# A change to a kernel

A Trainium2 kernel in raw Bass. Each change is traced through the code before it is run; then its result is given, and at the end why.

## The inputs

From the reference program:

~~~python
kernel_name = 'mk_flamingo_gated_d1_seqx_r4_b3d528'
~~~

The reference program's inputs, by name, type and shape:

~~~text
x: float32 [4, 512, 256]
ctx_1024: float32 [4, 512, 256]
g_xattn: float32 [1]
g_ffn: float32 [1]
L0_xattn_W_kv: float32 [256, 512]
L0_xattn_W_q: float32 [256, 256]
L0_xattn_W_proj: float32 [256, 256]
L0_xattn_b_proj: float32 [256]
L0_ffn_gate_w: float32 [8, 256]
L0_ffn_w_up: float32 [8, 768, 256]
L0_ffn_w_down: float32 [8, 256, 384]
L0_ffn_sg_gate: float32 [384, 256]
L0_ffn_sg_up: float32 [384, 256]
L0_ffn_sg_down: float32 [256, 384]
~~~

## The kernel

This version passes the check below. Parts that the changes do not touch are left out, as marked.

~~~python
from contextlib import ExitStack
import concourse.bass as bass
import numpy as np
from concourse import mybir
P = 128
F32, BF16, I32, U32 = mybir.dt.float32, mybir.dt.bfloat16, mybir.dt.int32, mybir.dt.uint32
ALU = mybir.AluOpType
ACT = mybir.ActivationFunctionType
AX = mybir.AxisListType
B, T, D = 4, 512, 256
N = B * T
NT = N // P
TB = T // P
DC = D // P
H, HD = 16, 16
HG = 4
NG = H // HG
UNITS = B * NG
VW = 32
E, HALF, FFN = 8, 384, 768
FC = HALF // P
TOPK = 2
MAX_BLOCKS = (TOPK * N + E * (P - 1)) // P
EPS = 1e-5
K_RUNS = ((0, 1, 2), (0,), (0, 1))
Q_RUNS = ((0, 1), (0, 1, 2), (0,))
PROJECT_AT = (0, 2, 4, 6, 12, 14)
assert 2 * len(PROJECT_AT) == NT - TB
QK_ORDER = [(a, b) for b in range(B) for a in (1, 0)]
OUTS = 2 * (H // 4) + 1
K_PARTS, Q_PARTS = sum(K_RUNS, ()), sum(Q_RUNS, ())
assert sorted(zip(K_PARTS, Q_PARTS)) == [(i, j) for i in range(3) for j in range(3 - i)]
KROWS = len(K_PARTS) * HD
MROWS = 3
LOADS = len(K_RUNS) + len(Q_RUNS) + 1
def build(nc, x, ctxT, g_xattn, g_ffn, w_kv, w_q, w_proj, b_proj, gateT, w_upT, w_downT, out):
    qk_parts = nc.dram_tensor("qk_parts", (2, B, NG, 3, HD * HG, T), BF16, kind="Internal").ap()
    v_rows = nc.dram_tensor("v_rows", (B, P, TB, H * VW), F32, kind="Internal").ap()
    x_slots = nc.dram_tensor("x_slots", (MAX_BLOCKS * P, D), F32, kind="Internal").ap()
    y_slots = nc.dram_tensor("y_slots", (MAX_BLOCKS * P, D), F32, kind="Internal").ap()
    x_dram = x.rearrange("b (t p) d -> p (b t) d", p=P)
    out_dram = out.rearrange("b (t p) d -> p (b t) d", p=P)
    with ExitStack() as ctx:
        def sb(name, shape, dt=F32):
            return ctx.enter_context(nc.sbuf_tensor(name, shape, dt))
        def sem(name):
            return ctx.enter_context(nc.semaphore(name))
        x_sb = sb("x_sb", [P, NT, D])
        rows = sb("rows", [P, NT, D])
        xnT = sb("xnT", [P, DC, N])
        ctx_region = sb("ctx_region", [P, DC * N])
        ctx_sb = ctx_region[:, :].rearrange("p (c n) -> p c n", c=DC)
        probs = ctx_region[:, :].rearrange("p (s n) -> p s n", n=T)
        up_region = sb("up_region", [P, (E + 1) * DC * FFN])
        w_up = up_region[:, :].rearrange("p (e c f) -> p e c f", e=E + 1, c=DC)
        dn_region = sb("dn_region", [P, (E + 1) * FC * D])
        w_dn = dn_region[:, :].rearrange("p (e f n) -> p e f n", e=E + 1, f=FC)
        part_words = B * 2 * 3 * DC * T // 2
        parts = up_region[:, 0:part_words].bitcast(BF16).rearrange("p (b a j c n) -> p b a j c n", b=B, a=2, j=3, c=DC)
        resid = dn_region[:, 0:2 * DC * T].rearrange("p (a c n) -> p a c n", a=2, c=DC)
        v_sb = dn_region[:, 2 * DC * T:2 * DC * T + 2 * TB * H * VW].rearrange(
            "p (s k h w) -> p s k h w", s=2, k=TB, h=H)
        unit_words = 2 * 4 * HG * T // 2 + 4 * TB * HG * VW
        unit_region = sb("unit_region", [P, unit_words])
        k_unit = unit_region[:, 0:4 * HG * T // 2].bitcast(BF16).rearrange("p (s h n) -> p s h n", s=4, h=HG)
        q_unit = unit_region[:, 4 * HG * T // 2:4 * HG * T].bitcast(BF16).rearrange(
            "p (s h n) -> p s h n", s=4, h=HG)
        v_unit = unit_region[:, 4 * HG * T:unit_words].rearrange("p (s k c) -> p s k c", s=4, k=TB)
        attnT = xnT[:, :, N - T:N - T + 2 * P].rearrange("p c (s n) -> p s c n", s=2)
        used = [0]
        def work(words, pattern, **sizes):
            a = used[0]
            used[0] += words
            assert used[0] <= unit_words
            return unit_region[:, a:a + words].rearrange(pattern, **sizes)
        sh_gate = work(FC * T, "p (f n) -> p f n", f=FC)
        sh_hT = work(FC * T, "p (f n) -> p f n", f=FC)
        blk_x = work(2 * D, "p (s d) -> p s d", s=2)
        blk_xT = work(2 * D, "p (s c n) -> p s c n", s=2, c=DC)
        blk_gate = work(HALF, "p f -> p f")
        blk_h = work(HALF, "p f -> p f")
        blk_hT = work(HALF, "p (f n) -> p f n", f=FC)
        blk_y = work(2 * D, "p (s d) -> p s d", s=2)
        logits = work(NT * E, "p (t e) -> p t e", t=NT)
# ... lines 85 to 88 left out
        GB = 3
        got = work(GB * 2 * D, "p (s k d) -> p s k d", s=GB, k=2)
        wq_sb = sb("wq_sb", [P, DC, D])
        wkv_sb = sb("wkv_sb", [P, DC, 2 * D])
        wp_sb = sb("wp_sb", [P, DC, D])
        gate_sb = sb("gate_sb", [P, DC, E])
        bias_sb = sb("bias_sb", [P, D])
        gates = sb("gates", [P, 2])
        tanh_g = sb("tanh_g", [P, 2])
        eps_sb = sb("eps_sb", [P, 1])
        ident = sb("ident", [P, P])
        stats = sb("stats", [P, NT, 6])
        mean_var = sb("mean_var", [P, NT, 2])
# ... lines 102 to 111 left out
        before = sb("before", [P, P], BF16)
# ... lines 113 to 127 left out
        block_e = sb("block_e", [P, MAX_BLOCKS])
        block_ei = sb("block_ei", [P, MAX_BLOCKS], I32)
        slot_f = sb("slot_f", [P, 2, NT])
        slot_i = sb("slot_i", [P, 2, NT], I32)
        pexp = sb("pexp", [P, 2, NT])
        wsel = sb("wsel", [P, 2, NT])
        ps = [ctx.enter_context(nc.psum_tensor(f"ps{i}", [P, 4, 512], F32)) for i in range(2)]
        def bank(i, n=1):
            return ps[i // 4][:, i % 4, :] if n == 1 else ps[i // 4][:, i % 4:i % 4 + n, :]
        x_in = [sem(f"x_in{b}") for b in range(B)]
        ctx_in = [sem(f"ctx_in{b}") for b in range(B)]
        w_attn_in, wq_in = sem("w_attn_in"), sem("wq_in")
        small_in = sem("small_in")
        const_step = sem("const_step")
        ident_done = sem("ident_done")
        tanh_done = sem("tanh_done")
        bias_done = sem("bias_done")
        ones_rows = sem("ones_rows")
        v_ones = sem("v_ones")
# ... lines 147 to 152 left out
        rowsT_ps = sem("rowsT_ps")
        rowsT_sb = sem("rowsT_sb")
        k_ps, v_ps, q_ps = sem("k_ps"), sem("v_ps"), sem("q_ps")
        high_done = sem("high_done")
# ... lines 157 to 177 left out
        atT_ps, atT_sb = sem("atT_ps"), sem("atT_sb")
        proj_ps = sem("proj_ps")
        x1_done = sem("x1_done")
# ... lines 181 to 207 left out
        def _(sp):
            for b in range(B):
                if b == 0:
                    sp.dma_start(wkv_sb[:, :, :], w_kv.rearrange("(c p) n -> p c n", p=P)).then_inc(w_attn_in, 16)
                sp.dma_start(ctx_sb[:, :, b * T:(b + 1) * T],
                             ctxT.rearrange("(c p) n -> p c n", p=P)[:, :, b * T:(b + 1) * T]).then_inc(ctx_in[b], 16)
                sp.dma_start(x_sb[:, b * TB:(b + 1) * TB, :], x_dram[:, b * TB:(b + 1) * TB, :]).then_inc(x_in[b], 16)
                if b == 0:
                    sp.dma_start(wq_sb[:, :, :], w_q.rearrange("(c p) n -> p c n", p=P)).then_inc(wq_in, 16)
            def load_unit(b, g):
                for a, dst, runs in ((1, k_unit, K_RUNS), (0, q_unit, Q_RUNS)):
                    row = 0
                    for run in runs:
                        n = len(run)
                        src = qk_parts[a, bass.ds(b, 1), g, 0:n, :, :].rearrange("a j (d h) n -> (a j d) (h n)", h=HG)
                        to = dst[row:row + n * HD, g, :, :].rearrange("p h n -> p (h n)")
                        sp.dma_start(to, src).then_inc(unit_in[g], 16)
                        row += n * HD
                src = v_rows[bass.ds(b, 1), :, :, g * HG * VW:(g + 1) * HG * VW].rearrange("a p k c -> p (a k) c")
                sp.dma_start(v_unit[:, g, :, :], src).then_inc(unit_in[g], 16)
            for n, (a, b) in enumerate(QK_ORDER):
                sp.wait_ge(low_done, n + 1)
                for g in range(NG):
                    half = P // 2 * (g % 2)
                    sp.dma_start(qk_parts[a, b, g, :, :, :].rearrange("j r n -> r j n"),
                                 parts[half:half + P // 2, b, a, :, g // 2, :]).then_inc(qkv_out[b], 16)
                if a == 1:
                    sp.wait_ge(v_done, b + 1)
# ... lines 236 to 243 left out
            def send_max(u, g):
                sp.wait_ge(nm_split, u + 1)
                for j in range(MROWS):
                    dst = q_unit[KROWS + j:KROWS + j + 1, g, :, :].rearrange("a h (t n) -> a (h t) n", n=P)
                    sp.dma_start(dst, nm_parts[:, j, :]).then_inc(nm_in[g], 16)
# ... lines 249 to 256 left out
            def load_block(j, s):
                sp.dma_start(blk_x[:, s, :], x_slots[bass.ds(j * P, P), :]).then_inc(bx_in[s], 16)
            def store_block(j, s):
                sp.wait_ge(by_sb, j + 1)
                sp.dma_start(y_slots[bass.ds(j * P, P), :], blk_y[:, s, :]).then_inc(by_out[s], 16)
# ... lines 262 to 268 left out
            def sp_block(j, s, load):
                if load:
                    sp.wait_ge(bxT_ps, j + 3)
                    load_block(j + 4, s)
                store_block(j, s)
            sp_block(0, 0, True)
            PAIRS = (MAX_BLOCKS - 5) // 2
# ... lines 276 to 280 left out
            for t in range(NT):
                sp.wait_ge(added, t + 1)
                sp.dma_start(out_dram[:, t, :], x_sb[:, t, :]).then_inc(out_done, 16)
            sp.wait_ge(out_done, 16 * NT)
        @block.gpsimd
        def _(pool):
            nc.gpsimd.memset(ident[:, :], 0.0).then_inc(const_step, 1)
            pool.wait_ge(const_step, 1)
            nc.gpsimd.affine_select(out=ident[:, :], in_=ident[:, :], compare_op=ALU.not_equal, fill=1.0, base=0,
# ... lines 290 to 316 left out
            for t in range(NT):
                pool.wait_ge(rows_done, t // TB + 1)
                nc.gpsimd.tensor_tensor(x_sb[:, t, :], x_sb[:, t, :], bias_sb[:, :], ALU.add).then_inc(resid_base, 1)
            pool.wait_ge(resid_base, NT)
            def split_max(u):
# ... lines 322 to 337 left out
            for t in range(NT):
                for k in range(TOPK):
                    pool.indirect_dma_start(
                        out=x_slots[:, :], out_offset=bass.IndirectOffsetOnAxis(ap=slot_i[:, k, t:t + 1], axis=0),
                        in_=rows[:, t, :], in_offset=None).then_inc(scattered, 16)
            for s in range(2):
                pool.wait_ge(by_out[s], 16 * ((MAX_BLOCKS + 1 - s) // 2))
# ... lines 345 to 353 left out
        def _(act):
            act.dma_start(gates[:, 0:1], g_xattn.partition_broadcast(P)).then_inc(small_in, 16)
            act.dma_start(gates[:, 1:2], g_ffn.partition_broadcast(P)).then_inc(small_in, 16)
            act.dma_start(bias_sb[:, :], b_proj.partition_broadcast(P)).then_inc(small_in, 16)
            act.dma_start(wp_sb[:, :, :], w_proj.rearrange("(c p) n -> p c n", p=P)).then_inc(small_in, 16)
            act.dma_start(gate_sb[:, :, :], gateT.rearrange("(c p) n -> p c n", p=P)).then_inc(small_in, 16)
            act.wait_ge(small_in, 16 * 5)
            nc.scalar.activation(tanh_g[:, :], gates[:, :], ACT.Tanh).then_inc(tanh_done, 1)
            def std_of(b, n):
                act.wait_ge(var_done, n)
                nc.scalar.activation(std[:, b * TB:(b + 1) * TB], mean_var[:, b * TB:(b + 1) * TB, 1], ACT.Sqrt,
                                     bias=eps_sb[:, 0:1]).then_inc(std_done, 1)
            def mid_part(n):
                a, b = QK_ORDER[n]
                act.wait_ge(resid_done, n + 1)
                nc.scalar.copy(parts[:, b, a, 1, :, :], resid[:, a, :, :]).then_inc(mid_done, 1)
            for b in range(B):
                std_of(b, b + 1)
            for b in range(B):
                act.wait_ge(rowsT_ps, b + 1)
                nc.scalar.copy(xnT[:, :, b * T:(b + 1) * T], bank(0, 2)).then_inc(rowsT_sb, 1)
                act.wait_ge(k_ps, b + 1)
                nc.scalar.copy(parts[:, b, 1, 0, :, :], bank(4, 2)).then_inc(high_done, 1)
                if b >= 1:
                    mid_part(2 * b - 1)
# ... lines 379 to 390 left out
            def load_expert(e):
                act.dma_start(w_up[:, bass.ds(e, 1), :, :].rearrange("p a c f -> p (a c) f"),
                              w_upT[bass.ds(e, 1), :, :].rearrange("a (c p) f -> p (a c) f", p=P)).then_inc(w_ffn_in, 16)
                act.dma_start(w_dn[:, bass.ds(e, 1), :, :].rearrange("p a c n -> p (a c) n"),
                              w_downT[bass.ds(e, 1), :, :].rearrange("a (c p) n -> p (a c) n", p=P)
                              ).then_inc(w_ffn_in, 16)
            def copy_max(u):
                if not isinstance(u, int) or u >= 1:
                    act.wait_ge(nm_split, u)
                act.wait_ge(nmT_ps, u + 1)
                nc.scalar.copy(nmT[:, :], bank(7)[0:HG * TB, 0:P]).then_inc(nmT_sb, 1)
            def copy_out(u, s):
                act.wait_ge(pv_done, u * TB + TB)
                nc.scalar.copy(o_sb[:, s, :], bank(6)).then_inc(o_done, 1)
            def exp_slot(u, g, first=False, more_max=True):
                for k in range(TB * HG):
                    kt = k // HG
                    if k % HG == 0 and not (first and kt < 2):
                        act.wait_ge(pv_done, u * TB + kt - 1)
                    act.wait_ge(score_ps, u * TB * HG + k + 1)
                    nc.scalar.activation(probs[:, k % 8, :], bank(4 + k % 2), ACT.Exp).then_inc(exp_done, 1)
                    if k == 3 and not first:
                        copy_out(u - 1, (g + 1) % 2)
                    if k == 4 and more_max:
                        copy_max(u + 1)
            copy_max(0)
# ... lines 417 to 422 left out
                        load_expert(b * 3 + r - 1)
                    exp_slot(b * NG + r, r % NG)
            act.dma_start(x_slots.rearrange("(j p) d -> p j d", p=P),
                          zeros[:, :].unsqueeze(1).to_broadcast([P, MAX_BLOCKS, D])).then_inc(zero_out, 16)
            for u in range(UNITS - 3, UNITS):
                exp_slot(u, u % NG, more_max=u + 1 < UNITS)
            copy_out(UNITS - 1, (UNITS - 1) % 2)
            def copy_rowsT(b):
                act.wait_ge(rowsT_ps, B + b + 1)
                nc.scalar.copy(xnT[:, 0, b * T:(b + 1) * T], bank(2))
                nc.scalar.copy(xnT[:, 1, b * T:(b + 1) * T], bank(5)).then_inc(rowsT_sb, 1)
            for b in range(B):
                std_of(b, B + b + 1)
            for b in range(B):
                copy_rowsT(b)
            act.wait_ge(route, 3)
            nc.scalar.activation(pexp[:, 1, :], pexp[:, 0, :], ACT.Exp).then_inc(pexp_done, 1)
            def shared_silu(i, f):
                act.wait_ge(sh_up_ps, FC * i + f + 1)
                if not isinstance(i, int) or i >= 1:
                    act.wait_ge(sh_hid, FC * i + f - FC + 1)
                nc.scalar.activation(sh_gate[:, f, :], bank(f), ACT.Silu).then_inc(sh_silu, 1)
            for f in range(FC):
                shared_silu(0, f)
            with act.Fori(1, B - 1) as i:
                for f in range(FC):
                    shared_silu(i, f)
            def block_silu(j, first=False):
                act.wait_ge(bup_ps, 2 * j + 1)
                if not first:
                    act.wait_ge(bhid, j)
                nc.scalar.activation(blk_gate[:, :], blk_gu_bank(j, 0), ACT.Silu).then_inc(bsilu, 1)
            def blk_gu_bank(j, which):
                return bank(2 * par[0] + which)[:, 0:HALF]
            def block_hT(j, first=False):
                act.wait_ge(bhT_ps, j + 1)
                if not first:
                    act.wait_ge(by_ps, j)
                nc.scalar.copy(blk_hT[:, :, :], bank(5)[:, 0:HALF].rearrange("p (f n) -> p f n", f=FC)
                               ).then_inc(bhT_sb, 1)
            par = [0]
# ... lines 464 to 479 left out
        def _(dve):
            nc.vector.memset(eps_sb[:, :], EPS)
            dve.sem_inc(attn_rows, 1)
            def ln_stats(b, n):
                for t in range(b * TB, (b + 1) * TB):
                    last = nc.vector.bn_stats(stats[:, t, :], x_sb[:, t, :])
                last.then_inc(stat_done, 1)
                dve.wait_ge(stat_done, n)
                for t in range(b * TB, (b + 1) * TB):
                    last = nc.vector.bn_aggr(mean_var[:, t, :], stats[:, t, :])
                last.then_inc(var_done, 1)
            def ln_apply(b, n):
                dve.wait_ge(std_done, n)
                nc.vector.reciprocal(rstd[:, b * TB:(b + 1) * TB], std[:, b * TB:(b + 1) * TB]).then_inc(rstd_done, 1)
                dve.wait_ge(rstd_done, n)
                for t in range(b * TB, (b + 1) * TB):
                    last = nc.vector.tensor_scalar(rows[:, t, :], x_sb[:, t, :], mean_var[:, t, 0:1],
                                                   rstd[:, t:t + 1], ALU.subtract, ALU.mult)
                last.then_inc(rows_done, 1)
# ... lines 499 to 506 left out
            def low_part(i):
                a, b = QK_ORDER[i]
                dve.wait_ge(mid_done, i + 1)
                nc.vector.tensor_tensor(parts[:, b, a, 2, :, :], resid[:, a, :, :], parts[:, b, a, 1, :, :],
                                        ALU.subtract).then_inc(low_done, 1)
            for n, (a, b) in enumerate(QK_ORDER, 1):
# ... lines 513 to 522 left out
                if n == 2:
                    dve.wait_ge(ident_done, 1)
                    nc.vector.tensor_reduce(same_e[:, :], ident[:, :].rearrange("p (t e) -> p e t", e=E), AX.X,
                                            ALU.add).then_inc(route, 1)
                    dve.wait_ge(route, 1)
                    nc.vector.tensor_copy(same_e_bf[:, :], same_e[:, :])
# ... lines 529 to 531 left out
            def max_pair(w, p, s):
                dve.wait_ge(pair_ps, 8 * w + p + 1)
                nc.vector.tensor_reduce(neg_max[:, s, 2 * p:2 * p + 2], bank(2 * (p % 2), 2), AX.X, ALU.max,
                                        negate=True).then_inc(max_done, 1)
            def normalise(u, b, g):
                dve.wait_ge(oT_ps, u + 1)
                o4 = bank(7).rearrange("p (t h w) -> p t h w", t=TB, h=HG)
                nc.vector.reciprocal(rinv[:, :, :], o4[:, :, :, HD]).then_inc(rinv_done, 1)
                dve.wait_ge(rinv_done, u + 1)
                dst = rows[:, bass.ds(b * TB, TB), g * HG * HD:(g + 1) * HG * HD].rearrange(
                    "p t (h w) -> p t h w", h=HG)
                nc.vector.tensor_tensor(dst, o4[:, :, :, 0:HD],
                                        rinv[:, :, :].unsqueeze(3).to_broadcast([P, TB, HG, HD]), ALU.mult
                                        ).then_inc(attn_rows, 1)
            dve.wait_ge(const_step, 3)
# ... lines 547 to 551 left out
            def dve_slot(u, bu, gu, s, more_max):
                for p in range(8):
                    if more_max:
                        max_pair(u + 2, p, s)
                    if p == 6:
                        normalise(u - 1, bu, gu)
            with dve.Fori(0, B - 1) as b:
                for r in range(1, NG + 1):
                    dve_slot(b * NG + r, b, r - 1, r % 2, True)
            dve_slot(UNITS - 3, B - 1, NG - 4, (UNITS - 3) % 2, True)
            def residual(t):
                if t == 1:
                    dve.wait_ge(resid_base, NT)
                if t >= 1:
                    q = t - 1
                    out_bank = bank(3 if q % 2 else (2 if q < NT - TB else 4))[:, 0:D]
                    dve.wait_ge(proj_ps, q + 1)
                    nc.vector.scalar_tensor_tensor(x_sb[:, q, :], out_bank, tanh_g[:, 0:1], x_sb[:, q, :],
                                                   ALU.mult, ALU.add).then_inc(x1_done, 1)
                if t < NT:
                    dve.wait_ge(atT_ps, t + 1)
                    if t >= 2:
                        dve.wait_ge(proj_ps, t - 1)
                    nc.vector.tensor_copy(attnT[:, t % 2, :, :], bank(t % 2)[:, 0:D].rearrange("p (c n) -> p c n", c=DC)
                                          ).then_inc(atT_sb, 1)
            for i, u in enumerate((UNITS - 2, UNITS - 1)):
                for n, k in enumerate(PROJECT_AT):
                    if k > 11 and PROJECT_AT[n - 1] <= 11:
                        normalise(u - 1, (u - 1) // NG, (u - 1) % NG)
                    residual(i * len(PROJECT_AT) + n)
            def stats2(b):
                dve.wait_ge(x1_done, min((b + 1) * TB, NT))
                ln_stats(b, B + b + 1)
            stats2(0)
            stats2(1)
            normalise(UNITS - 1, B - 1, NG - 1)
            residual(NT - TB)
            stats2(2)
            ln_apply(0, B + 1)
            residual(NT - TB + 1)
            residual(NT - TB + 2)
            ln_apply(1, B + 2)
            residual(NT - TB + 3)
            residual(NT)
            stats2(3)
            ln_apply(2, B + 3)
            ln_apply(3, B + 4)
            def shared_hidden(i, first):
                for f in range(FC):
                    dve.wait_ge(sh_silu, FC * i + f + 1)
                    if not first:
                        dve.wait_ge(sh_y_ps, 2 * i)
                    nc.vector.tensor_tensor(sh_hT[:, f, :], sh_gate[:, f, :], bank(3 + f), ALU.mult
                                            ).then_inc(sh_hid, 1)
            def shared_added(i):
                for q in range(2):
                    dve.wait_ge(sh_y_ps, 2 * i + q + 1)
                    dst = x_sb[:, bass.ds(i * TB + 2 * q, 2), :]
                    nc.vector.scalar_tensor_tensor(dst, bank(6 * q).rearrange("p (t d) -> p t d", t=2),
                                                   tanh_g[:, 1:2], dst, ALU.mult, ALU.add).then_inc(sh_added, 1)
            r = [2]
            def step(ins):
                r[0] += 1
                ins.then_inc(route, 1)
                dve.wait_ge(route, r[0])
# ... lines 617 to 628 left out
            step(nc.vector.tensor_copy(topi[:, :, :], top8_idx[:, :, 0:2].rearrange("p t k -> p k t")))
            for k in range(TOPK):
                last = nc.vector.tensor_tensor(onehot[:, k, :, :], topi[:, k, :].unsqueeze(2).to_broadcast([P, NT, E]),
                                               iota_e[:, :].unsqueeze(1).to_broadcast([P, NT, E]), ALU.is_equal)
            step(last)
            nc.vector.tensor_tensor(chosen[:, :, :], onehot[:, 0, :, :], onehot[:, 1, :, :], ALU.add
                                    ).then_inc(chosen_done, 1)
            dve.wait_ge(totals_ps, 1)
            nc.vector.tensor_copy(totals[:, :], bank(7)[:, 128:129].to_broadcast([P, P])).then_inc(totals_sb, 1)
            shared_hidden(0, True)
            shared_added(0)
            dve.wait_ge(rank_ps, 1)
            nc.vector.tensor_copy(rank[:, :, :], bank(7)[:, 256:256 + NT * E].rearrange("p (t e) -> p t e", e=E))
            step(nc.vector.tensor_copy(count[:, :], bank(7)[:, 384:384 + E]))
            step(nc.vector.tensor_scalar(count_i[:, :], count[:, :], float(P - 1), None, ALU.add))
            step(nc.vector.tensor_scalar(blocks_i[:, :], count_i[:, :], 7, None, ALU.logical_shift_right))
            step(nc.vector.tensor_copy(blocks[:, :], blocks_i[:, :]))
            step(nc.vector.tensor_tensor_scan(ends[:, :], ones_bf[:, 0:E], blocks[:, :], 0.0, ALU.mult, ALU.add))
            step(nc.vector.tensor_tensor(base[:, :], ends[:, :], blocks[:, :], ALU.subtract))
            step(nc.vector.scalar_tensor_tensor(rank[:, :, :], base[:, :].unsqueeze(1).to_broadcast([P, NT, E]),
                                                float(P), rank[:, :, :], ALU.mult, ALU.add))
            step(nc.vector.tensor_tensor(onehot[:, :, :, :], onehot[:, :, :, :],
                                         rank[:, :, :].unsqueeze(1).to_broadcast([P, 2, NT, E]), ALU.mult))
            step(nc.vector.tensor_reduce(slot_f[:, :, :], onehot[:, :, :, :], AX.X, ALU.add))
            nc.vector.tensor_copy(slot_i[:, :, :], slot_f[:, :, :]).then_inc(slots_done, 1)
            step(nc.vector.tensor_tensor(past[:, :, :], ends[:, :].unsqueeze(1).to_broadcast([P, MAX_BLOCKS, E]),
                                         iota_b[:, :].unsqueeze(2).to_broadcast([P, MAX_BLOCKS, E]), ALU.is_le))
            step(nc.vector.tensor_reduce(block_e[:, :], past[:, :, :], AX.X, ALU.add))
            nc.vector.tensor_scalar(block_ei[:, :], block_e[:, :], float(E - 1), None, ALU.min).then_inc(slots_done, 1)
            dve.wait_ge(pexp_done, 1)
            step(nc.vector.tensor_scalar(wsel[:, 1, :], pexp[:, 1, :], 1.0, None, ALU.add))
            step(nc.vector.reciprocal(wsel[:, 0, :], wsel[:, 1, :]))
            step(nc.vector.tensor_scalar(wsel[:, 0, :], wsel[:, 0, :], tanh_g[:, 1:2], None, ALU.mult))
            nc.vector.tensor_tensor(wsel[:, 1, :], wsel[:, 0, :], pexp[:, 1, :], ALU.mult).then_inc(wsel_done, 1)
            with dve.Fori(1, B - 1) as i:
                shared_hidden(i, False)
                shared_added(i)
            def copy_xT(j, s, first=False):
                dve.wait_ge(bxT_ps, j + 1)
                if not first:
                    dve.wait_ge(bup_ps, 2 * j - 2)
                nc.vector.tensor_copy(blk_xT[:, s, :, :], bank(4)[:, 0:D].rearrange("p (c n) -> p c n", c=DC)
                                      ).then_inc(bxT_sb, 1)
            def hidden(j, s, first=False):
                dve.wait_ge(bsilu, j + 1)
                dve.wait_ge(bup_ps, 2 * j + 2)
                if not first:
                    dve.wait_ge(bhT_ps, j)
                nc.vector.tensor_tensor(blk_h[:, :], blk_gate[:, :], bank(2 * s + 1)[:, 0:HALF], ALU.mult
                                        ).then_inc(bhid, 1)
            def copy_y(j, s, first=False):
                dve.wait_ge(by_ps, j + 1)
                if not first:
                    dve.wait_ge(by_out[s], ((j - s) // 2 if isinstance(j, int) else j_half[0]) * 16)
                nc.vector.tensor_copy(blk_y[:, s, :], bank(6 + s)[:, 0:D]).then_inc(by_sb, 1)
            j_half = [None]
# ... lines 685 to 705 left out
            for t in range(NT):
# ... lines 707 to 711 left out
                nc.vector.scalar_tensor_tensor(x_sb[:, t, :], got[:, t % GB, 0, :], wsel[:, 0, t:t + 1], x_sb[:, t, :],
                                               ALU.mult, ALU.add).then_inc(x1_done, 1)
                dve.wait_ge(x1_done, NT + t + 1)
                nc.vector.scalar_tensor_tensor(x_sb[:, t, :], got[:, t % GB, 1, :], wsel[:, 1, t:t + 1], x_sb[:, t, :],
                                               ALU.mult, ALU.add).then_inc(added, 1)
        @block.tensor
        def _(pe):
            def mm(o_, w, m, start=True, stop=True):
                return nc.tensor.matmul(o_, w, m, start=start, stop=stop)
            pe.wait_ge(ident_done, 1)
# ... lines 722 to 739 left out
            def project_q(b):
                pe.wait_ge(rows_done, b + 1)
                if b >= 1:
                    pe.wait_ge(rowsT_sb, b)
                for t in range(TB):
                    for c in range(DC):
                        last = nc.tensor.transpose(bank(c)[:, t * P:(t + 1) * P],
                                                   rows[:, b * TB + t, c * P:(c + 1) * P], ident[:, :])
                last.then_inc(rowsT_ps, 1)
                pe.wait_ge(rowsT_sb, b + 1)
                if b == 0:
                    pe.wait_ge(wq_in, 16)
# ... lines 752 to 761 left out
            def max_tile(w, i, s, waits):
                p = i // 2
                if i % 2 == 0 and waits(p):
                    pe.wait_ge(max_done, 8 * w + p - 1)
                h, qt = i // TB, i % TB
                last = mm(bank(2 * (p % 2) + i % 2), q_unit[0:KROWS, s, h, qt * P:(qt + 1) * P],
                          k_unit[0:KROWS, s, h, :])
                if i % 2 == 1:
                    last.then_inc(pair_ps, 1)
            def turn_max(w, s):
                pe.wait_ge(max_done, 8 * w + 8)
                nc.tensor.transpose(bank(7)[:, 0:P], neg_max[:, s, :], ident[:, :]).then_inc(nmT_ps, 1)
            def pv(u, s, kt, half, first=False):
                if half == 0:
                    pe.wait_ge(exp_done, u * TB * HG + kt * HG + HG)
                    if kt == 0 and not first:
                        pe.wait_ge(o_done, u)
                cols = slice(half * T // 2, (half + 1) * T // 2)
                for h in range(HG):
                    last = nc.tensor.matmul(bank(6)[h * VW:(h + 1) * VW, cols], v_unit[:, s, kt, h * VW:(h + 1) * VW],
                                            probs[:, (kt * HG + h) % 8, cols], start=kt == 0 and half == 0,
                                            stop=kt == TB - 1, skip_group_check=True)
                if half == 1:
                    last.then_inc(pv_done, 1)
            def turn_out(u, s, qt):
                if qt == 0:
                    pe.wait_ge(o_done, u + 1)
                last = nc.tensor.transpose(bank(7)[:, qt * P:(qt + 1) * P], o_sb[:, s, qt * P:(qt + 1) * P], ident[:, :])
                if qt == TB - 1:
                    last.then_inc(oT_ps, 1)
            def slot(u, bu, r, first=False, more_max=True, more_turn=True, also=lambda k: None):
                s, w = r % NG, (r + 2) % NG
                if more_max:
                    pe.wait_ge(unit_in[w], 16 * LOADS * (bu + (r + 2) // NG + 1))
                pe.wait_ge(nm_in[s], 16 * MROWS * (bu + r // NG + 1))
                for k in range(TB * HG):
                    kt, h = k // HG, k % HG
                    if not (first and k < 2):
                        pe.wait_ge(exp_done, u * TB * HG + k - 1)
                    mm(bank(4 + k % 2), k_unit[0:KROWS + MROWS, s, h, kt * P:(kt + 1) * P],
                       q_unit[0:KROWS + MROWS, s, h, :]).then_inc(score_ps, 1)
                    if more_max:
                        max_tile(u + 2, k, w, lambda p: True)
                    if k in (2, 3) and not first:
                        pv(u - 1, (r - 1) % NG, TB - 1, k - 2)
                    if k == TURN_MAX and more_turn:
                        if first:
                            pe.wait_ge(nmT_sb, 1)
                        else:
                            pe.wait_ge(attn_rows, u)
                        turn_max(u + 1, (r + 1) % 2)
                    if k in TURN_OUT and not first:
                        if k == TURN_OUT[0]:
                            if more_turn:
                                pe.wait_ge(nmT_sb, u + 2)
                            else:
                                pe.wait_ge(attn_rows, u)
                        turn_out(u - 1, (r - 1) % 2, k - TURN_OUT[0])
                    if kt >= 1 and k % 2 == 1:
                        pv(u, s, kt - 1, k % HG // 2, first)
                    also(k)
            TURN_MAX, TURN_OUT = 1, (8, 9, 10, 11)
            pe.wait_ge(ones_rows, 1)
            pe.wait_ge(const_step, 3)
            pe.wait_ge(rowsT_sb, B)
            pe.wait_ge(resid_done, 2 * B)
            pe.wait_ge(v_done, B)
            for w in range(2):
                pe.wait_ge(unit_in[w], 16 * LOADS)
                for i in range(16):
                    max_tile(w, i, w, lambda p, w=w: w > 0 or p >= 2)
                if w == 0:
                    turn_max(0, 0)
            slot(0, 0, 0, first=True)
            with pe.Fori(0, B - 1) as b:
                for r in range(1, NG + 1):
                    slot(b * NG + r, b, r)
            def proj_bank(t):
                return bank(3 if t % 2 else (2 if t < NT - TB else 4))[:, 0:D]
            def project_out(t):
                if t >= 1:
                    q = t - 1
                    pe.wait_ge(atT_sb, q + 1)
                    if q >= 2:
                        pe.wait_ge(x1_done, q - 1)
                    for c in range(DC):
                        last = mm(proj_bank(q), attnT[:, q % 2, c, :], wp_sb[:, c, :], c == 0, c == DC - 1)
                    last.then_inc(proj_ps, 1)
                if t < NT:
                    if t >= 2:
                        pe.wait_ge(atT_sb, t - 1)
                    for c in range(DC):
                        last = nc.tensor.transpose(bank(t % 2)[:, c * P:(c + 1) * P], rows[:, t, c * P:(c + 1) * P],
                                                   ident[:, :])
                    last.then_inc(atT_ps, 1)
            slot(UNITS - 3, B - 1, NG - 3)
            pe.wait_ge(small_in, 16 * 5)
            pe.wait_ge(max_done, 8 * UNITS)
            pe.wait_ge(attn_rows, (B - 1) * NG + 1)
            for u in (UNITS - 2, UNITS - 1):
                base_t = (u - UNITS + 2) * len(PROJECT_AT)
                slot(u, B - 1, u % NG, more_max=False, more_turn=u + 1 < UNITS,
                     also=lambda k: project_out(base_t + PROJECT_AT.index(k)) if k in PROJECT_AT else None)
            for half in range(2):
                pv(UNITS - 1, (UNITS - 1) % NG, TB - 1, half)
            pe.wait_ge(attn_rows, UNITS)
            for qt in range(TB):
                turn_out(UNITS - 1, (UNITS - 1) % 2, qt)
            def turn_rows(b):
                pe.wait_ge(rows_done, B + b + 1)
                if b >= 1:
                    pe.wait_ge(rowsT_sb, B + b)
                else:
                    pe.wait_ge(x1_done, NT)
                for t in range(TB):
                    for c in range(DC):
                        last = nc.tensor.transpose(bank(2 + 3 * c)[:, t * P:(t + 1) * P],
                                                   rows[:, b * TB + t, c * P:(c + 1) * P], ident[:, :])
                last.then_inc(rowsT_ps, 1)
            def router(b):
                pe.wait_ge(rowsT_sb, B + b + 1)
                for t in range(b * TB, (b + 1) * TB):
                    for c in range(DC):
                        last = mm(bank(7)[:, t * E:(t + 1) * E], xnT[:, c, t * P:(t + 1) * P], gate_sb[:, c, :],
                                  c == 0, c == DC - 1)
                last.then_inc(logit_ps, 1)
            def shared_up(i, f, first):
                if not first:
                    pe.wait_ge(sh_hid, FC * i + f - FC + 1)
                    if f == 0:
                        pe.wait_ge(sh_added, 2 * i - 1)
                for half in range(2):
                    for c in range(DC):
                        col = half * HALF + f * P
                        last = mm(bank(3 * half + f), w_up[:, E, c, col:col + P], xnT[:, c, bass.ds(i * T, T)],
                                  c == 0, c == DC - 1)
                last.then_inc(sh_up_ps, 1)
            def shared_down(i, first):
                pe.wait_ge(sh_hid, FC * i + FC)
                for q in range(2):
                    if not first and q == 1:
                        pe.wait_ge(sh_added, 2 * i)
                    for t in range(2):
                        for f in range(FC):
                            tok = (2 * q + t) * P
                            last = mm(bank(6 * q)[:, t * D:(t + 1) * D], sh_hT[:, f, tok:tok + P], w_dn[:, E, f, :],
                                      f == 0, f == FC - 1)
                    last.then_inc(sh_y_ps, 1)
            pe.wait_ge(attn_rows, UNITS + 1)
            for t in range(NT - TB, NT + 1):
                project_out(t)
            turn_rows(0)
            router(0)
            turn_rows(1)
            router(1)
            turn_rows(2)
            router(2)
            pe.wait_ge(w_ffn_in, 16 * 2 * (E + 1))
            shared_up(0, 0, True)
            turn_rows(3)
            router(3)
            pe.wait_ge(rowsT_sb, 2 * B)
            shared_up(0, 1, True)
            shared_up(0, 2, True)
            pe.wait_ge(chosen_done, 3)
            mm(bank(7)[:, 128:129], chosen[:, :, :].rearrange("p t e -> p (t e)"), ones_bf[:, 0:1]).then_inc(totals_ps, 1)
            shared_down(0, True)
            pe.wait_ge(totals_sb, 1)
            pe.wait_ge(const_step, 8)
            mm(bank(7)[:, 256:256 + NT * E], before[:, :], chosen[:, :, :].rearrange("p t e -> p (t e)"), True, False)
            mm(bank(7)[:, 256:256 + NT * E], totals[:, :], before_tile[:, :, :].rearrange("p t e -> p (t e)"),
               False, True)
            mm(bank(7)[:, 384:384 + E], totals[:, :], same_e_bf[:, :]).then_inc(rank_ps, 1)
            with pe.Fori(1, B - 1) as i:
                for f in range(FC):
                    shared_up(i, f, False)
                shared_down(i, False)
            def expert(j):
                return pe.value_load(block_ei[0:1, bass.ds(j, 1)], min_val=0, max_val=E - 1)
            def turn_x(j, s, half, first=False):
                pe.wait_ge(bx_in[s], 16 * (half + 1))
                if not first:
                    pe.wait_ge(bxT_sb, j)
                for c in range(DC):
                    last = nc.tensor.transpose(bank(4)[:, c * P:(c + 1) * P], blk_x[:, s, c * P:(c + 1) * P],
                                               ident[:, :])
                last.then_inc(bxT_ps, 1)
            def up(j, s, first=False):
                e = expert(j)
                pe.wait_ge(bxT_sb, j + 1)
                if not first:
                    pe.wait_ge(bhid, j - 1)
                for g in range(2):
                    for c in range(DC):
                        last = mm(bank(2 * s + g)[:, 0:HALF], blk_xT[:, s, c, :],
                                  w_up[:, bass.ds(e, 1), c, g * HALF:(g + 1) * HALF].rearrange("p a f -> p (a f)"),
                                  c == 0, c == DC - 1)
                    last.then_inc(bup_ps, 1)
            def turn_h(j, first=False):
                pe.wait_ge(bhid, j + 1)
                if not first:
                    pe.wait_ge(bhT_sb, j)
                for f in range(FC):
                    last = nc.tensor.transpose(bank(5)[:, f * P:(f + 1) * P], blk_h[:, f * P:(f + 1) * P], ident[:, :])
                last.then_inc(bhT_ps, 1)
            def down(j, s, first=False):
                e = expert(j)
                pe.wait_ge(bhT_sb, j + 1)
                if not first:
                    pe.wait_ge(by_sb, j - 1)
                for f in range(FC):
                    last = mm(bank(6 + s)[:, 0:D], blk_hT[:, f, :],
                              w_dn[:, bass.ds(e, 1), f, :].rearrange("p a n -> p (a n)"), f == 0, f == FC - 1)
                last.then_inc(by_ps, 1)
# ... lines 976 to 1005 left out
def kernel(x, ctx_1024, g_xattn, g_ffn, L0_xattn_W_kv, L0_xattn_W_q, L0_xattn_W_proj, L0_xattn_b_proj,
# ... lines 1007 to 1009 left out
    def arr(a):
        return np.asarray(a)
    def by_unit(w):
        return w.reshape(D, NG, HG, HD).transpose(0, 1, 3, 2).reshape(D, D)
    shared_up = np.concatenate([arr(L0_ffn_sg_gate), arr(L0_ffn_sg_up)], axis=0)[None]
# ... lines 1015 to 1029 left out
    args = [nc.dram_tensor(f"in_{k}", v.shape, mybir.dt.from_np(v.dtype), kind="ExternalInput").ap()
            for k, v in host.items()]
    out = nc.dram_tensor("out", (B, T, D), F32, kind="ExternalOutput").ap()
# ... lines 1033 to 1036 left out
~~~

## The check

Each version is built for the chip and then run in the instruction-level simulator with its race detector on. The run must end, and the outputs must be finite and agree with the reference within bounds. A version can fail by a data race, a semaphore race, a deadlock, NaN or inf, wrong values, a read of memory that it has not written, or a refusal by the build. The simulator fills memory that was never written with NaN and refuses most reads of bytes that still belong to an earlier tile.

## Change 1, to the kernel above

~~~diff
--- before.py
+++ after.py
@@ -66,7 +66,7 @@
         q_unit = unit_region[:, 4 * HG * T // 2:4 * HG * T].bitcast(BF16).rearrange(
             "p (s h n) -> p s h n", s=4, h=HG)
         v_unit = unit_region[:, 4 * HG * T:unit_words].rearrange("p (s k c) -> p s k c", s=4, k=TB)
-        attnT = xnT[:, :, N - T:N - T + 2 * P].rearrange("p c (s n) -> p s c n", s=2)
+        attnT = xnT[:, :, N - T:N].rearrange("p c (s n) -> p s c n", s=TB)
         used = [0]
         def work(words, pattern, **sizes):
             a = used[0]
@@ -134,6 +134,12 @@
         ps = [ctx.enter_context(nc.psum_tensor(f"ps{i}", [P, 4, 512], F32)) for i in range(2)]
         def bank(i, n=1):
             return ps[i // 4][:, i % 4, :] if n == 1 else ps[i // 4][:, i % 4:i % 4 + n, :]
+        def turned(t):
+            return bank(t % 2 if t < NT - TB else (0, 1, 6, 7)[t % TB])[:, 0:D]
+        def projected(t):
+            return bank(2 + t % 2 if t < NT - TB else (4, 3, 2, 5)[t % TB])[:, 0:D]
+        def rowsT_bank(b, c):
+            return bank(((0, 6), (1, 4))[b % 2][c])
         x_in = [sem(f"x_in{b}") for b in range(B)]
         ctx_in = [sem(f"ctx_in{b}") for b in range(B)]
         w_attn_in, wq_in = sem("w_attn_in"), sem("wq_in")
@@ -429,12 +435,20 @@
             copy_out(UNITS - 1, (UNITS - 1) % 2)
             def copy_rowsT(b):
                 act.wait_ge(rowsT_ps, B + b + 1)
-                nc.scalar.copy(xnT[:, 0, b * T:(b + 1) * T], bank(2))
-                nc.scalar.copy(xnT[:, 1, b * T:(b + 1) * T], bank(5)).then_inc(rowsT_sb, 1)
-            for b in range(B):
-                std_of(b, B + b + 1)
-            for b in range(B):
-                copy_rowsT(b)
+                for c in range(DC):
+                    last = nc.scalar.copy(xnT[:, c, b * T:(b + 1) * T], rowsT_bank(b, c))
+                last.then_inc(rowsT_sb, 1)
+            std_of(0, B + 1)
+            std_of(1, B + 2)
+            for t in range(NT - TB, NT):
+                act.wait_ge(atT_ps, t + 1)
+                nc.scalar.copy(attnT[:, t % TB, :, :], turned(t).rearrange("p (c n) -> p c n", c=DC)).then_inc(atT_sb, 1)
+            std_of(2, B + 3)
+            copy_rowsT(0)
+            copy_rowsT(1)
+            std_of(3, B + 4)
+            copy_rowsT(2)
+            copy_rowsT(3)
             act.wait_ge(route, 3)
             nc.scalar.activation(pexp[:, 1, :], pexp[:, 0, :], ACT.Exp).then_inc(pexp_done, 1)
             def shared_silu(i, f):
@@ -563,41 +577,38 @@
                 if t == 1:
                     dve.wait_ge(resid_base, NT)
                 if t >= 1:
-                    q = t - 1
-                    out_bank = bank(3 if q % 2 else (2 if q < NT - TB else 4))[:, 0:D]
-                    dve.wait_ge(proj_ps, q + 1)
-                    nc.vector.scalar_tensor_tensor(x_sb[:, q, :], out_bank, tanh_g[:, 0:1], x_sb[:, q, :],
-                                                   ALU.mult, ALU.add).then_inc(x1_done, 1)
-                if t < NT:
+                    dve.wait_ge(proj_ps, t)
+                    nc.vector.scalar_tensor_tensor(x_sb[:, t - 1, :], projected(t - 1), tanh_g[:, 0:1],
+                                                   x_sb[:, t - 1, :], ALU.mult, ALU.add).then_inc(x1_done, 1)
+                if t < NT - TB:
                     dve.wait_ge(atT_ps, t + 1)
-                    if t >= 2:
-                        dve.wait_ge(proj_ps, t - 1)
-                    nc.vector.tensor_copy(attnT[:, t % 2, :, :], bank(t % 2)[:, 0:D].rearrange("p (c n) -> p c n", c=DC)
+                    if t >= TB:
+                        dve.wait_ge(proj_ps, t - TB + 1)
+                    nc.vector.tensor_copy(attnT[:, t % TB, :, :], turned(t).rearrange("p (c n) -> p c n", c=DC)
                                           ).then_inc(atT_sb, 1)
+            def stats2(b):
+                dve.wait_ge(x1_done, (b + 1) * TB)
+                ln_stats(b, B + b + 1)
             for i, u in enumerate((UNITS - 2, UNITS - 1)):
                 for n, k in enumerate(PROJECT_AT):
                     if k > 11 and PROJECT_AT[n - 1] <= 11:
                         normalise(u - 1, (u - 1) // NG, (u - 1) % NG)
-                    residual(i * len(PROJECT_AT) + n)
-            def stats2(b):
-                dve.wait_ge(x1_done, min((b + 1) * TB, NT))
-                ln_stats(b, B + b + 1)
-            stats2(0)
-            stats2(1)
+                    t = i * len(PROJECT_AT) + n
+                    residual(t)
+                    if t > TB and t % TB == 1:
+                        stats2(t // TB - 1)
             normalise(UNITS - 1, B - 1, NG - 1)
             residual(NT - TB)
             stats2(2)
             ln_apply(0, B + 1)
-            residual(NT - TB + 1)
-            residual(NT - TB + 2)
             ln_apply(1, B + 2)
-            residual(NT - TB + 3)
-            residual(NT)
+            for t in range(NT - TB + 1, NT + 1):
+                residual(t)
             stats2(3)
             ln_apply(2, B + 3)
             ln_apply(3, B + 4)
-            def shared_hidden(i, first):
-                for f in range(FC):
+            def shared_hidden(i, first, chunks=range(FC)):
+                for f in chunks:
                     dve.wait_ge(sh_silu, FC * i + f + 1)
                     if not first:
                         dve.wait_ge(sh_y_ps, 2 * i)
@@ -635,8 +646,7 @@
                                     ).then_inc(chosen_done, 1)
             dve.wait_ge(totals_ps, 1)
             nc.vector.tensor_copy(totals[:, :], bank(7)[:, 128:129].to_broadcast([P, P])).then_inc(totals_sb, 1)
-            shared_hidden(0, True)
-            shared_added(0)
+            shared_hidden(0, True, range(1))
             dve.wait_ge(rank_ps, 1)
             nc.vector.tensor_copy(rank[:, :, :], bank(7)[:, 256:256 + NT * E].rearrange("p (t e) -> p t e", e=E))
             step(nc.vector.tensor_copy(count[:, :], bank(7)[:, 384:384 + E]))
@@ -655,11 +665,13 @@
                                          iota_b[:, :].unsqueeze(2).to_broadcast([P, MAX_BLOCKS, E]), ALU.is_le))
             step(nc.vector.tensor_reduce(block_e[:, :], past[:, :, :], AX.X, ALU.add))
             nc.vector.tensor_scalar(block_ei[:, :], block_e[:, :], float(E - 1), None, ALU.min).then_inc(slots_done, 1)
+            shared_hidden(0, True, range(1, FC))
             dve.wait_ge(pexp_done, 1)
             step(nc.vector.tensor_scalar(wsel[:, 1, :], pexp[:, 1, :], 1.0, None, ALU.add))
             step(nc.vector.reciprocal(wsel[:, 0, :], wsel[:, 1, :]))
             step(nc.vector.tensor_scalar(wsel[:, 0, :], wsel[:, 0, :], tanh_g[:, 1:2], None, ALU.mult))
             nc.vector.tensor_tensor(wsel[:, 1, :], wsel[:, 0, :], pexp[:, 1, :], ALU.mult).then_inc(wsel_done, 1)
+            shared_added(0)
             with dve.Fori(1, B - 1) as i:
                 shared_hidden(i, False)
                 shared_added(i)
@@ -836,24 +848,23 @@
             with pe.Fori(0, B - 1) as b:
                 for r in range(1, NG + 1):
                     slot(b * NG + r, b, r)
-            def proj_bank(t):
-                return bank(3 if t % 2 else (2 if t < NT - TB else 4))[:, 0:D]
+            def turn_attn(t):
+                for c in range(DC):
+                    last = nc.tensor.transpose(turned(t)[:, c * P:(c + 1) * P], rows[:, t, c * P:(c + 1) * P],
+                                               ident[:, :])
+                last.then_inc(atT_ps, 1)
+            def project(t):
+                pe.wait_ge(atT_sb, t + 1)
+                for c in range(DC):
+                    last = mm(projected(t), attnT[:, t % TB, c, :], wp_sb[:, c, :], c == 0, c == DC - 1)
+                last.then_inc(proj_ps, 1)
             def project_out(t):
                 if t >= 1:
-                    q = t - 1
-                    pe.wait_ge(atT_sb, q + 1)
-                    if q >= 2:
-                        pe.wait_ge(x1_done, q - 1)
-                    for c in range(DC):
-                        last = mm(proj_bank(q), attnT[:, q % 2, c, :], wp_sb[:, c, :], c == 0, c == DC - 1)
-                    last.then_inc(proj_ps, 1)
-                if t < NT:
-                    if t >= 2:
-                        pe.wait_ge(atT_sb, t - 1)
-                    for c in range(DC):
-                        last = nc.tensor.transpose(bank(t % 2)[:, c * P:(c + 1) * P], rows[:, t, c * P:(c + 1) * P],
-                                                   ident[:, :])
-                    last.then_inc(atT_ps, 1)
+                    if t >= 3:
+                        pe.wait_ge(x1_done, t - 2)
+                    project(t - 1)
+                if t < NT - TB:
+                    turn_attn(t)
             slot(UNITS - 3, B - 1, NG - 3)
             pe.wait_ge(small_in, 16 * 5)
             pe.wait_ge(max_done, 8 * UNITS)
@@ -867,15 +878,18 @@
             pe.wait_ge(attn_rows, UNITS)
             for qt in range(TB):
                 turn_out(UNITS - 1, (UNITS - 1) % 2, qt)
+            project_out(NT - TB)
             def turn_rows(b):
                 pe.wait_ge(rows_done, B + b + 1)
-                if b >= 1:
-                    pe.wait_ge(rowsT_sb, B + b)
+                if b >= 2:
+                    pe.wait_ge(rowsT_sb, B + b - 1)
+                elif b == 1:
+                    pe.wait_ge(x1_done, NT - TB + 1)
                 else:
-                    pe.wait_ge(x1_done, NT)
+                    pe.wait_ge(atT_sb, NT)
                 for t in range(TB):
                     for c in range(DC):
-                        last = nc.tensor.transpose(bank(2 + 3 * c)[:, t * P:(t + 1) * P],
+                        last = nc.tensor.transpose(rowsT_bank(b, c)[:, t * P:(t + 1) * P],
                                                    rows[:, b * TB + t, c * P:(c + 1) * P], ident[:, :])
                 last.then_inc(rowsT_ps, 1)
             def router(b):
@@ -908,30 +922,34 @@
                                       f == 0, f == FC - 1)
                     last.then_inc(sh_y_ps, 1)
             pe.wait_ge(attn_rows, UNITS + 1)
-            for t in range(NT - TB, NT + 1):
-                project_out(t)
-            turn_rows(0)
-            router(0)
-            turn_rows(1)
-            router(1)
-            turn_rows(2)
-            router(2)
+            for t in range(NT - TB, NT):
+                turn_attn(t)
+            for t in range(NT - TB, NT):
+                if t == NT - TB + 1:
+                    pe.wait_ge(x1_done, NT - TB)
+                project(t)
+            for b in range(2):
+                turn_rows(b)
+            for b in range(2):
+                router(b)
+            for b in range(2, B):
+                turn_rows(b)
+            for b in range(2, B):
+                router(b)
             pe.wait_ge(w_ffn_in, 16 * 2 * (E + 1))
+            pe.wait_ge(x1_done, NT)
             shared_up(0, 0, True)
-            turn_rows(3)
-            router(3)
-            pe.wait_ge(rowsT_sb, 2 * B)
-            shared_up(0, 1, True)
-            shared_up(0, 2, True)
             pe.wait_ge(chosen_done, 3)
             mm(bank(7)[:, 128:129], chosen[:, :, :].rearrange("p t e -> p (t e)"), ones_bf[:, 0:1]).then_inc(totals_ps, 1)
-            shared_down(0, True)
+            shared_up(0, 1, True)
             pe.wait_ge(totals_sb, 1)
             pe.wait_ge(const_step, 8)
             mm(bank(7)[:, 256:256 + NT * E], before[:, :], chosen[:, :, :].rearrange("p t e -> p (t e)"), True, False)
             mm(bank(7)[:, 256:256 + NT * E], totals[:, :], before_tile[:, :, :].rearrange("p t e -> p (t e)"),
                False, True)
             mm(bank(7)[:, 384:384 + E], totals[:, :], same_e_bf[:, :]).then_inc(rank_ps, 1)
+            shared_up(0, 2, True)
+            shared_down(0, True)
             with pe.Fori(1, B - 1) as i:
                 for f in range(FC):
                     shared_up(i, f, False)
~~~

### Trace

1. The hunks, in order.
   - `attnT` grows from two to four 128-column slots over `xnT[:, :, N-T:N]`.
   - `turned`, `projected` and `rowsT_bank` name PSUM banks.
   - ACT takes the last four attnT copies (`atT_sb`) and interleaves `std_of` with `copy_rowsT`.
   - DVE `residual` drops its copy for t >= 12, `stats2` moves into the loop, and `ln_apply` is reordered.
   - DVE `shared_hidden(0)` is split around the routing, and `shared_added(0)` moves after `wsel`.
   - PE gets `turn_attn`, `project` and `project_out`, with new waits in `turn_rows`.
   - The PE tail reorders projections, routers, totals, ranks and `shared_up`.

2. Shapes and names. N-T:N is 512 columns, split s=4, n=128. `attnT[:, t % TB, :, :]` is [P, 2, 128], and so is `turned(t).rearrange(...)` from 256 columns. ACT may read PSUM and write SBUF, and both sides are fp32. In `2 + t % 2 if t < NT - TB else ...` the conditional binds last: q=0 gives bank 2, q=11 bank 3, q=12..15 banks 4, 3, 2, 5. No allocation is added.

3. Can the wider attnT hit live xnT data? Columns N-T:N hold batch 3's normalised rows for the q projection. PE consumes those before the scores. DVE's first copy waits on `atT_ps`, which PE raises far later. At the other end, `copy_rowsT(3)` writes the columns after `rowsT_ps` 8, raised by `turn_rows(3)`, which follows project(15) on PE. The Trainium skill's TensorE page says matmuls start and complete in program order, so the readers have finished.

4. attnT slot reuse. DVE at t=4 waits `proj_ps` 1, so project(0) has left slot 0. At t=7 it waits 4, and at t=11 it waits 8, which is project(7). ACT at t=12 reuses slot 0, read by project(8). It waits `atT_ps` 13, raised by turn_attn(12), which stands after project(11) on PE. ACT at t=15 reuses slot 3, read by project(11), also earlier on PE. Reuse holds.

5. Can the two incrementers of `atT_sb` meet the wrong wait? DVE gives 1..12. project(11) runs `pe.wait_ge(atT_sb, t + 1)` with 12, before turn_attn(12) raises `atT_ps` to 13. ACT waits 13 before its first increment, so all DVE increments precede ACT's. project(12) then waits 13 and project(15) waits 16. The two streams are ordered through PE.

6. Banks in the attention slots. project_out(1) and (2) write banks 2 and 3 after `pe.wait_ge(max_done, 8 * UNITS)`. project_out(3) writes bank 2 again and waits `x1_done` 1, which is residual(1) reading q=0. For t=7, project(6) waits `x1_done` 5, so q=4 is read. For t=12, project(11) waits 10, so q=9 is read. turn_attn(t) overwrites the bank of t-2. The project(t-1) just before it waits `atT_sb` t, covering that copy and the removed `atT_sb, t - 1` wait.

7. Does moving `stats2` stall DVE? It fires at t=5 (needs `x1_done` 4, has 5) and t=9 (needs 8, has 9). Both come from DVE itself. `ln_stats` waits `stat_done` 5 and 6 in order. The first-pass readers of mean_var ended before attention. project_out(10), at k=12 of the last slot, needs residual(9) and `x1_done` 8; normalise(14) needs turn_out at k=8..11, whose `attn_rows` 15 comes from normalise(13). No cycle appears.

8. Banks for the last four tiles. After turn_out, project_out(12) runs project(11). Then `pe.wait_ge(attn_rows, UNITS + 1)` means normalise(15) has read bank 7. turn_attn(12..15) writes 0, 1, 6, 7. Banks 0 and 1 (t=10, 11) were copied, since `atT_sb` reached 12. Bank 6 was read by copy_out(15), closed by `o_done` 16 in turn_out.
   project(12) writes bank 4 and project(15) bank 5. The last exp reads there are closed by pv's `exp_done` wait for the full count. project(13) and (14) write 3 and 2 after `x1_done` 12, so q=11 and q=10 are read.

9. The cross-engine chain in the tail.
   - ACT does std_of(0) and std_of(1) (`var_done` 5 and 6, given by then), then the four copies.
   - DVE does normalise(15), residual(12) (`proj_ps` 12), stats2(2), ln_apply(0) and ln_apply(1) (`std_done` 5 and 6), then residual(13..16).
   - PE's project(13) needs only residual(12).
   - std_of(2) follows the copies and has `var_done` 7.
   - std_of(3) follows copy_rowsT(0) and (1), which need turn_rows(0) and (1), hence `rows_done` 5 and 6 and `x1_done` 13.
   - ln_apply(3) needs std_of(3), and turn_rows(3) needs ln_apply(3).

   The chain runs forward. The rows overwritten by ln_apply(0) are 0..3, whose transposes DVE saw through `atT_ps` 4. For rows 12..15 it has seen `proj_ps` 16.

10. `turn_rows` banks. b=0 uses 0 and 6 after `atT_sb` 16, so turned(12) and (14) are read. b=1 uses 1 and 4: turned(13) is covered too, and projected(12) by `x1_done` 13. b=2 waits `rowsT_sb` 5 for 0 and 6, and b=3 waits 6 for 1 and 4. router(0) enters bank 7 after ACT read turned(15), again `atT_sb` 16.

11. Shared expert. shared_up(0,0) writes 0 and 3: router(2) waited `rowsT_sb` 7, and `x1_done` NT covers projected(13). shared_up(0,1) writes 1 and 4: router(3) waited 8, which replaces the removed `2 * B` wait. shared_up(0,2) writes 2 and 5, also under `x1_done` 16. shared_down(0) writes 0 and 6 after `sh_hid` 3, so the silu of bank 0 is finished.

12. Deadlock in the split routing? DVE: totals copy, hidden chunk 0 (`sh_silu` 1), `rank_ps`, routing, chunks 1 and 2, wsel, added(0). ACT: pexp after `route` 3, then silu 0..2. PE: shared_up 0, totals, shared_up 1, wait `totals_sb`, ranks, shared_up 2, down. Each wait points to something earlier: `chosen_done` 3 precedes hidden chunk 0, and `rank_ps` needs only `totals_sb`. Chunks 1 and 2 need shared_up(0,2), before shared_down. `sh_hid` still counts 1, 2, 3. Bank 7's rank write follows the totals read. In the Fori at i=1, shared_up waits `sh_added` 1, given by DVE without needing it.

13. The routing lines that read the logits, the PE start of projection and lines 976 on are left out. The order of `logit_ps` increments is unchanged, and no printed line conflicts with them.

14. Weighing. The riskiest new access is ACT's write of attnT slots 0..3 for t=12..15 with no `proj_ps` wait. It is closed by `act.wait_ge(atT_ps, t + 1)` together with turn_attn standing after project(11) on PE. Next is turn_rows(1) on bank 4, closed by `pe.wait_ge(x1_done, NT - TB + 1)`. No fault was found, so the forecast is that the version should pass.

Verdict before the run: it passes the check (chance of passing: 88 in 100).

### Result

The version passed the check.

## Why change 1 passed

A near version failed with a data race:

~~~text
PsumBankConflict: PSUM bank conflict (core 0): Activation READ(ps0) and the earlier PE WRITE(ps0) both use PSUM bank 0, partitions 0-31, and nothing orders them: the earlier instruction is PE instruction #1254 and engine Activation is only synchronized with PE instructions through #1250.
Prior Instruction I-3760 :  PE Matmult out=[dt.float32@ps0_set+384:[[2048, 128], [1, 128]]] in=[dt.float32@ident_set:[[128, 128], [1, 128]], dt.float32@rows_set+3712:[[4096, 128], [1, 128]]] start_tensor_calc=True stop_tensor_calc=True is_transpose=True tile_size=(128, 128) tile_position=(0, 0)  update:S[atT_ps]++1
[cut]
~~~

From that version to this one:

~~~diff
--- before.py
+++ after.py
@@ -136,13 +136,9 @@
             return ps[i // 4][:, i % 4, :] if n == 1 else ps[i // 4][:, i % 4:i % 4 + n, :]
         def turned(t):
-            half = 0 if t < NT - TB else (t - NT + TB) // 2
-            return bank(t % 2)[:, half * D:(half + 1) * D]
+            return bank(t % 2 if t < NT - TB else (0, 1, 6, 7)[t % TB])[:, 0:D]
         def projected(t):
-            if t < NT - TB:
-                return bank(2 + t % 2)[:, 0:D]
-            half = (t - NT + TB) // 2
-            return bank(4 - t % 2)[:, half * D:(half + 1) * D]
+            return bank(2 + t % 2 if t < NT - TB else (4, 3, 2, 5)[t % TB])[:, 0:D]
         def rowsT_bank(b, c):
-            return bank((2, 1)[b % 2] + (3, 5)[b % 2] * c)
+            return bank(((0, 6), (1, 4))[b % 2][c])
         x_in = [sem(f"x_in{b}") for b in range(B)]
         ctx_in = [sem(f"ctx_in{b}") for b in range(B)]
@@ -676,4 +672,5 @@
             step(nc.vector.tensor_scalar(wsel[:, 0, :], wsel[:, 0, :], tanh_g[:, 1:2], None, ALU.mult))
             nc.vector.tensor_tensor(wsel[:, 1, :], wsel[:, 0, :], pexp[:, 1, :], ALU.mult).then_inc(wsel_done, 1)
+            shared_added(0)
             with dve.Fori(1, B - 1) as i:
                 shared_hidden(i, False)
@@ -887,4 +884,8 @@
                 if b >= 2:
                     pe.wait_ge(rowsT_sb, B + b - 1)
+                elif b == 1:
+                    pe.wait_ge(x1_done, NT - TB + 1)
+                else:
+                    pe.wait_ge(atT_sb, NT)
                 for t in range(TB):
                     for c in range(DC):
~~~

The passing version could most easily have broken where PE transposes the last four tiles back to back while ACT copies them out. `turn_attn(12..15)` has no wait between tiles, and ACT's `act.wait_ge(atT_ps, t + 1)` orders each copy only behind its own tile.

This line keeps it right: `(0, 1, 6, 7)[t % TB]` gives each of the four tiles its own bank, so a later transpose cannot meet ACT's read of an earlier one.

The near version used `bank(t % 2)` with a half chosen by `(t - NT + TB) // 2`. Tiles 12 and 14 then shared bank 0, in different columns. The message names the write: `ps0_set+384` is half 1, second chunk, and `rows_set+3712` is 14·256 + 128, so tile 14. ACT is synchronized through #1250. Two transposes per tile put #1250 at the end of tile 12 and #1254 at the end of tile 14, so the read is tile 12's copy.

The rule is the Trainium skill's PSUM page and the message: engines collide by bank and quadrant, even on disjoint columns.

On a chip. No chip run of this version is shown, and a pass in the simulator leaves that open.

The trace in hindsight. The forecast was right. Step 8 decided it: it listed banks 0, 1, 6, 7 for the last tiles and cleared their earlier readers. It did not say that the distinct banks also keep ACT's copy apart from the next transposes, which is the risk the near run exposed; step 14 named attnT reuse as riskiest instead.

Step 9 is false at "project(13) needs only residual(12)": `project` also waits `atT_sb` 14, which ACT's second copy of the last four supplies. The chain still runs forward. Step 12 is false in the same way at "`rank_ps` needs only `totals_sb`": the rank matmuls also stand behind `pe.wait_ge(const_step, 8)`, a wait that the change leaves as it was.

Steps 3 and 13 lean on left-out lines (the `project_q` readers, the logits readers). The pass settles those doubts in the simulator.

To carry over. When copies of back-to-back PE transposes move to another engine with no wait between tiles, and each copy waits only for its own tile, check that every tile in flight has its own PSUM bank; separate columns of one bank do not keep PE's write and ACT's read apart.
